# A change to a kernel

A Trainium2 kernel in Tile. Each change is traced through the code before it is run; then its result is given, and at the end why.

## The inputs

From the reference program:

~~~python
kernel_name = 'mk_adaln_d1_jaxref_r4_f38356'
_drawn_inputs = setup_inputs
def setup_inputs(seed: int=0):
    np.random.seed(seed)
    _w = jnp.asarray
    def _L0_attn_setup():
        import jax, jax.numpy as jnp
        import numpy as np
        HEADS = 16
        DIM_HEAD = 64
        SCALE = DIM_HEAD ** (-0.5)
        key = jax.random.key(seed)
        k1, k2, k3 = jax.random.split(key, 3)
        B, N, D = (4, 1024, 256)
        inner = HEADS * DIM_HEAD
        x = jax.random.normal(k1, (B, N, D), dtype=jnp.float32)
        w_qkv = jax.random.normal(k2, (D, 3 * inner), dtype=jnp.float32) * D ** (-0.5)
        w_out = jax.random.normal(k3, (inner, D), dtype=jnp.float32) * inner ** (-0.5)
        b_out = jnp.zeros((D,), dtype=jnp.float32)
        return {'x': x, 'w_qkv': w_qkv, 'w_out': w_out, 'b_out': b_out}
    _L0_attn_in = _L0_attn_setup()
    def _L0_ffn_setup():
        import jax, jax.numpy as jnp
        import numpy as np
        B, S, F, E, K = (4, 256, 256, 8, 2)
        H = 4 * F
        key = jax.random.key(seed)
        ks = jax.random.split(key, 7)
        def xavier(k, shape):
            fan_in, fan_out = (shape[-2], shape[-1])
            scale = jnp.sqrt(6.0 / (fan_in + fan_out))
            return jax.random.uniform(k, shape, jnp.float32, -scale, scale)
        return {'x': jax.random.normal(ks[0], (B, S, F), jnp.float32), 'Wg': xavier(ks[1], (F, E)), 'bg': jnp.zeros((E,), jnp.float32), 'W1': xavier(ks[2], (E, F, H)), 'b1': jnp.zeros((E, H), jnp.float32), 'W2': xavier(ks[3], (E, H, F)), 'b2': jnp.zeros((E, F), jnp.float32)}
    _L0_ffn_in = _L0_ffn_setup()
    _L0_c = _w((lambda *s: np.random.randn(*s).astype(np.float32) * 0.05)(1, 256))
    _L0_wmod = _w((lambda *s: np.random.randn(*s).astype(np.float32) * 0.05)(256, 6 * 256) * 256 ** (-0.5))
    _d = {'L0_attn_x': _L0_attn_in['x'], 'L0_attn_w_qkv': _L0_attn_in['w_qkv'], 'L0_attn_w_out': _L0_attn_in['w_out'], 'L0_attn_b_out': _L0_attn_in['b_out'], 'L0_ffn_Wg': _L0_ffn_in['Wg'], 'L0_ffn_bg': _L0_ffn_in['bg'], 'L0_ffn_W1': _L0_ffn_in['W1'], 'L0_ffn_b1': _L0_ffn_in['b1'], 'L0_ffn_W2': _L0_ffn_in['W2'], 'L0_ffn_b2': _L0_ffn_in['b2'], 'L0_c': _L0_c, 'L0_wmod': _L0_wmod}
    _x0 = _d['L0_attn_x']
    _d['L0_attn_x'] = jax.random.normal(jax.random.fold_in(jax.random.key(seed), 1), (1, 4096, 256), dtype=_x0.dtype)
    del _x0
    return _d
def setup_inputs(seed=0):
    import zlib
    import numpy as np
    out = dict(_drawn_inputs(seed))
    spreads = {'L0_attn_b_out': (0.0, 0.32),
     'L0_ffn_bg': (0.0, 0.504),
     'L0_ffn_b1': (0.0, 0.512),
     'L0_ffn_b2': (0.0, 0.417)}
    factors = {}
    for name, (base, spread) in spreads.items():
        noise = np.random.default_rng([zlib.crc32(name.encode()), seed]).standard_normal(out[name].shape)
        drawn = base * np.exp(spread * noise) if base else spread * noise
        out[name] = jnp.asarray(drawn.astype(out[name].dtype))
    for name, factor in factors.items():
        out[name] = (out[name] * factor).astype(out[name].dtype)
    return out
~~~

## The kernel

This version passes the check below. Parts that the changes do not touch are left out, as marked.

~~~python
from contextlib import ExitStack
from types import SimpleNamespace
import concourse.bass as bass
import concourse.tile as tile
from concourse import mybir
from concourse.masks import make_identity
from concourse._compat import with_exitstack
from concourse.ap import dram_disjoint_views
from concourse.bass import IndirectOffsetOnAxis, ds
FP = mybir.dt.float32
I32 = mybir.dt.int32
ENG = mybir.EngineType
AF = mybir.ActivationFunctionType
ALU = mybir.AluOpType
AX = mybir.AxisListType
P = 128
EPS = 1e-5
HEADS = 16
DH = 64
TPC = 4
BLK = 256
BT = BLK // P
class InOrder:
    def __init__(self, tc, engine):
        self.tc, self.engine, self.last = tc, engine, None
    def __getattr__(self, name):
        def call(*args, **kwargs):
            ins = getattr(self.engine, name)(*args, **kwargs)
            if self.last is not None:
# ... lines 30 to 32 left out
                self.tc.add_manual_dep(ins.ins, self.last.ins.name, order, reason="issue order")
# ... lines 34 to 53 left out
):
    nc = tc.nc
    dve, act, pool = (InOrder(tc, eng) for eng in (nc.vector, nc.scalar, nc.gpsimd))
    on = SimpleNamespace(pe=nc.tensor, dve=dve, act=nc.scalar, pool=nc.gpsimd, sp=nc.sync)
    _, N, D = x.shape
    INNER = HEADS * DH
    E, _, H = w1.shape
    KB = D // P
    HB = H // P
    PAIRS = HEADS // 2
    CH = TPC * P
    NCH = N // CH
    NT = N // P
    PPB = 4
# ... lines 68 to 80 stand in the diff
    ov = out[0].rearrange("(c p t) d -> c p t d", p=P, t=TPC)
    const = ctx.enter_context(tc.tile_pool(name="const", bufs=1))
    small = ctx.enter_context(tc.tile_pool(name="small", bufs=4))
    ident = const.tile([P, P], FP, tag="ident", name="ident")
    make_identity(nc, ident)
# ... lines 86 to 90 left out
    xs = [const.tile([P, TPC, D], FP, tag=f"x{i}", name=f"x{i}") for i in range(NCH)]
    hT = [const.tile([P, KB, CH], FP, tag=f"hT{i}", name=f"hT{i}") for i in range(NCH)]
    mv = const.tile([P, NT, 2], FP, tag="mv", name="mv")
    rstd = const.tile([P, NT], FP, tag="rstd", name="rstd")
# ... lines 95 to 97 left out
    weff = const.tile([P, KB, D + E], FP, tag="weff", name="weff")
    gate_w = const.tile([P, KB, 32], FP, tag="gate_w", name="gate_w")
    gate_c = const.tile([P, 2, 1, E], FP, tag="gate_c", name="gate_c")
    raw = const.tile([P, NT, E], FP, tag="raw", name="raw")
# ... lines 102 to 108 stand in the diff
    nc.gpsimd.memset(before, 1.0)
    nc.gpsimd.affine_select(
        before, before, pattern=[[1, P]], compare_op=ALU.is_gt, fill=0.0, base=0, channel_multiplier=-1
    )
    token = const.tile([P, NCH, TPC], I32, tag="token", name="token")
    nc.gpsimd.iota(token, pattern=[[CH, NCH], [1, TPC]], base=0, channel_multiplier=TPC)
    PADS = 1
    pad = const.tile([P, 1, PADS, ROW], FP, tag="pad", name="pad")
# ... lines 117 to 119 left out
    for lo, hi, base, step in (
        (0, EARLY, 0, 1),
        (EARLY, EARLY + PAIRED, 0, BT),
        (EARLY + PAIRED, NB, BT * PAIRED, 1),
        (NB, NB + E, 0, 1),
    ):
# ... lines 126 to 128 left out
    unit_no, exp_no = nums[:, :NB], nums[:, NB:]
# ... lines 130 to 136 left out
    region = const.tile([P, 1, E], FP, tag="region", name="region")
    nc.vector.tensor_scalar(region[:, 0, :], exp_no, float(N), None, ALU.mult)
    def transpose_chunk(pool, tag: str, src, i: int, col_scale: int, col_shift: int, plain):
        for kb in range(KB):
# ... lines 141 to 157 left out
    with tc.tile_pool(name="attn", bufs=1) as attn, tc.tile_pool(
        name="ps_w", bufs=2, space=bass.MemoryType.PSUM
    ) as ps_w:
        KA = NT - NCH
# ... lines 162 to 188 left out
        spare = qs_t[2].rearrange("p q w -> p (q w)")
# ... lines 190 to 197 left out
        wv = ka[0:KB]
        wvT = [ka[2 + z].rearrange("p (q f) -> p q f", f=D) for z in range(2)]
# ... lines 200 to 206 left out
        for half in range(2):
            cols = slice(half * 512, (half + 1) * 512)
# ... lines 209 to 221 left out
        nc.gpsimd.dma_start(bg_bc, bg.rearrange("(o e) -> o e", o=1).partition_broadcast(P))
        pads_v = routed.rearrange("(z g p r) w -> z p g (r w)", p=P, r=PADS, g=8)
        for z in range(E * N // (8 * P * PADS)):
# ... lines 225 to 231 stand in the diff
                nc.tensor.matmul(
                    pw[:, half * 512 : (half + 1) * 512],
                    hT[i][:, kb, t * P : (t + 1) * P],
                    w[:, kb, half * 512 : (half + 1) * 512],
# ... lines 236 to 238 left out
        with tc.tile_pool(name="ps_t", bufs=4, space=bass.MemoryType.PSUM) as ps_t:
# ... lines 240 to 411 left out
        with tc.tile_pool(name="ps_c", bufs=1, space=bass.MemoryType.PSUM) as ps_c:
            groups = [list(range(q, min(q + PPB, PAIRS))) for q in range(0, PAIRS, PPB)]
            pctx = [
                ps_c.tile([P, PPB, HW], FP, tag=f"c{g}", name=f"pctx{g}")
# ... lines 416 to 420 left out
            zeros = pad[0:1, 0, 0:1, :P]
            for acc in pctx:
                nc.tensor.matmul(
                    acc, zeros[:, 0, :], zeros[:, :, :HW].to_broadcast([1, PPB, HW]),
                    start=True, stop=False,
# ... lines 426 to 431 stand in the diff
            def exponents(s: int):
                n = order[s]
                ek = k_tile(n)
                qs, qv = split(s)
                pq = ps_w.tile([P, INNER], FP, tag="w", name="pq")
                for half in range(2):
# ... lines 438 to 444 left out
                act.activation(qv, qv, AF.Exp, scale=SCALE)
                (dve if s % 4 == 3 else pool).tensor_tensor(ek, ek, nk_bc, ALU.add)
                act.activation(ek, ek, AF.Exp)
            def softmax(s: int):
                _, qv = split(s)
# ... lines 450 to 456 stand in the diff
                    for j, q in enumerate(pairs):
                        for h in range(2):
                            nc.tensor.matmul(
                                pctx[g][h * DH : (h + 1) * DH, j, :],
                                ek[:, q * P + h * DH : q * P + (h + 1) * DH],
# ... lines 462 to 465 left out
            def after_context(s: int):
# ... lines 467 to 470 left out
                elif n < KB:
                    nc.sync.dma_start(wv[n], qkv_v[:, n, 2 * INNER :])
                elif n == 6:
                    nc.gpsimd.memset(ctxn, 0.0)
            nc.sync.dma_start(wo, w_out.rearrange("(q p) f -> p q f", p=P))
            for s in range(NT + LAG):
                if s < NT:
# ... lines 478 to 504 stand in the diff
                nc.vector.reciprocal(zr[:, q0 : q0 + nq, :], pctx[g][:, :nq, DH:HW])
                for hh in range(2):
                    r = slice(hh * DH, (hh + 1) * DH)
                    nc.vector.tensor_tensor(
                        ctxn[r, q0 : q0 + nq, r],
                        pctx[g][r, :nq, :DH],
# ... lines 511 to 524 left out
            for kb in range(KB):
                pw = ps_w.tile([P, D], FP, tag="w", name="pw")
                for q in range(PAIRS):
                    nc.tensor.matmul(
                        pw,
                        wvT[q // 4][:, q % 4, kb * P : (kb + 1) * P],
                        m_sb[q // 4][:, q % 4, :],
                        start=(q == 0),
                        stop=(q == PAIRS - 1),
# ... lines 534 to 541 stand in the diff
    lists = dram_disjoint_views(routed, 2 * NT)
    early_loads, later_sends = [], []
    def apart(ins, mine, others):
        for other in others:
            tc.declare_no_dep(
                ins.ins, other.ins, reason="the early blocks hold rows of the first chunks only"
            )
        mine.append(ins)
    residual_psum = ExitStack()
    ps_r = residual_psum.enter_context(
        tc.tile_pool(name="ps_r", bufs=3, space=bass.MemoryType.PSUM)
    )
    ps_s = residual_psum.enter_context(
# ... lines 555 to 574 stand in the diff
            for kb in range(KB):
                on.pe.transpose(
                    turned[:, fb, kb * P : (kb + 1) * P], weff[:, kb, fb * P : (fb + 1) * P], ident
                )
        weff_t = table.tile([P, KB, D], FP, tag="weff_t", name="weff_t")
        on.act.activation(weff_t, turned, AF.Identity)
        def rest():
            pw = ps_s.tile([P, KB, E], FP, tag="s", name="pwg")
            for kb in range(KB):
                for fb in range(KB):
                    on.pe.matmul(
                        pw[:, kb, :], weff_t[:, fb, kb * P : (kb + 1) * P], gate_w[:, fb, :E],
                        start=(fb == 0), stop=(fb == KB - 1),
                    )
# ... lines 589 to 619 stand in the diff
        def variance(self):
            t = self.tiles
            on.dve.tensor_scalar(rstd[:, t], mv[:, t, 1], EPS, None, ALU.add)
# ... lines 623 to 631 stand in the diff
    shift = table.tile([P, NT], FP, tag="shift", name="shift")
    def store(i: int):
# ... lines 634 to 642 stand in the diff
            self.n0, self.nt = chunks[0] * TPC, len(chunks) * TPC
            self.full = [P, self.nt, E]
        def per_token(self, name):
            return gate.tile([P, GT, 1], FP, tag=name, name=name)[:, : self.nt, :]
        def per_expert(self, name):
            return gate.tile([P, GT, E], FP, tag=name, name=name)[:, : self.nt, :]
        def first_greatest(self, hot, src, name):
            best = self.per_token(f"{name}_best")
            on.dve.tensor_reduce(best, src, AX.X, ALU.max)
            on.dve.tensor_tensor(hot, src, best.to_broadcast(self.full), ALU.is_equal)
# ... lines 653 to 672 stand in the diff
            self.prob = prob = self.per_expert("prob")
            on.dve.tensor_tensor(
                prob, raw[:, tiles, :], later[:, tiles, :] if added is None else added, ALU.add
            )
            on.dve.tensor_tensor(
                prob, prob, rstd[:, tiles].unsqueeze(2).to_broadcast(full), ALU.mult
            )
            on.dve.tensor_tensor(prob, prob, gate_c[:, 0].to_broadcast(full), ALU.add)
            top = self.per_token("top")
            on.dve.tensor_reduce(top, prob, AX.X, ALU.max)
            on.dve.tensor_tensor(prob, prob, top.to_broadcast(full), ALU.subtract)
        def power(self):
            on.act.activation(self.prob, self.prob, AF.Exp)
        def choose(self):
            full, prob = self.full, self.prob
            tot = self.per_token("tot")
# ... lines 689 to 699 stand in the diff
            self.first_greatest(self.hots[:, 1], rest, "hot2")
            self.both = self.per_expert("both")
            on.dve.tensor_tensor(self.both, self.hots[:, 0], self.hots[:, 1], ALU.add)
        def places(self):
            self.pp = psum_of("pp", GT, E)[:, : self.nt, :]
            on.pe.matmul(self.pp, before, self.both, start=True, stop=False)
            for t in range(self.nt - 1):
                on.pe.matmul(
                    self.pp[:, t + 1 :, :],
                    ones,
                    self.both[:, t : t + 1, :].to_broadcast([P, self.nt - 1 - t, E]),
                    start=False,
                    stop=False,
# ... lines 713 to 730 stand in the diff
            on.dve.tensor_tensor(seen[:, 0, :], seen[:, 0, :], self.here, ALU.add)
            of_hot = gate.tile([P, 2, GT, E], FP, tag="of_hot", name="of_hot")[:, :, :nt, :]
# ... lines 733 to 759 stand in the diff
        i = flat(f"{name}_i", dtype=I32)
        f = flat(f"{name}_f")
        on.dve.tensor_scalar(f, src, float(add), None, ALU.add)
        on.dve.tensor_copy(i, f)
        on.dve.tensor_scalar(i, i, shift, None, ALU.arith_shift_right)
        on.dve.tensor_copy(dst, i)
    def running(dst, src, name):
        wide = table.tile([P, E, E], FP, tag=f"{name}_w", name=f"{name}_w")
        on.dve.tensor_tensor(wide, src.unsqueeze(1).to_broadcast([P, E, E]), upto, ALU.mult)
        on.dve.tensor_reduce(dst, wide, AX.X, ALU.add)
    def counts(name):
        pn = psum_of(f"p{name}", 1, E)[:, 0, :]
        on.pe.matmul(pn, ones, seen[:, 0, :], start=True, stop=True)
# ... lines 773 to 779 stand in the diff
        def of(x):
            return x.unsqueeze(1).to_broadcast(wide)
        own = table.tile(wide, FP, tag=f"{name}_own", name=f"{name}_own")
        tmp = table.tile(wide, FP, tag=f"{name}_tmp", name=f"{name}_tmp")
        info = table.tile([P, 2, nb], FP, tag=f"{name}_info", name=f"{name}_info")
        on.dve.tensor_tensor(own, fb, of(lo), ALU.is_ge)
# ... lines 786 to 792 stand in the diff
        if kinds == 1:
            on.dve.tensor_copy(mine[:, b0 : b0 + nb, :], own)
        else:
            on.dve.tensor_tensor(
                mine[:, b0 : b0 + nb, :], own[:, :, :E], own[:, :, E:], ALU.add
            )
        of_expert = tmp[:, :, :E]
        on.dve.tensor_tensor(
            of_expert,
            mine[:, b0 : b0 + nb, :],
            exp_no.unsqueeze(1).to_broadcast([P, nb, E]),
            ALU.mult,
        )
        on.dve.tensor_reduce(info[:, 1, :], of_expert, AX.X, ALU.add)
        on.dve.tensor_copy(where[:, :, b0 : b0 + nb], info)
# ... lines 808 to 821 stand in the diff
        lo, hi, base = flat("lo2", 2 * E), flat("hi2", 2 * E), flat("base2", 2 * E)
        two, bottom = flat("two"), flat("bottom", 1)
        whole(units, cnt, 7, P - 1, "units")
        on.dve.tensor_tensor(units, units, taken[:, 0, :], ALU.subtract)
        whole(pairs, units, 1, 0, "pairs")
# ... lines 827 to 832 left out
        on.dve.tensor_scalar(hi[:, E:], hi[:, E:], bottom, None, ALU.add)
        on.dve.tensor_tensor(lo[:, E:], hi[:, E:], single, ALU.subtract)
        on.dve.scalar_tensor_tensor(
            base[:, :E], taken[:, 0, :], float(P), region[:, 0, :], ALU.mult, ALU.add
        )
# ... lines 838 to 887 stand in the diff
            where[0:1, 0, b : b + 1], engines=[ENG.SP], min_val=0, max_val=E * N - nt * P,
            skip_runtime_bounds_check_because=IN_RANGE,
        )
        e = nc.values_load(
# ... lines 892 to 898 stand in the diff
        xg = xpool.tile([P, BT, ROW], FP, tag="xg", name="xg")
        ins = on.sp.dma_start(
            xg[:, :nt, :], routed[ds(first, nt * P), :].rearrange("(j p) w -> p j w", p=P)
# ... lines 902 to 908 stand in the diff
        return xg, w1_sb, b1_sb, w2_sb, b2_sb
    def prepare(b: int, xg):
        nt = tiles_of(b)
        xT = bpool.tile([P, KB, BLK], FP, tag="xT", name="xT")
        for kb in range(KB):
# ... lines 914 to 918 left out
            on.act.activation(
                xT[:, kb, : nt * P], pt[:, : nt * P], AF.Identity,
                bias=mod_sb[:, 2, kb : kb + 1], scale=mod_sb[:, 3, kb : kb + 1],
            )
        return xT
    def weights_of(b: int, xg):
        nt = tiles_of(b)
        who = npool.tile([P, BT], I32, tag="who", name="who")
# ... lines 927 to 935 left out
    def hidden(b: int, xT, b1_sb, w1_sb):
        rows = tiles_of(b) * P
# ... lines 938 to 952 left out
    def project(b: int, gl, w2_sb, b2_sb, who, gs):
        ys = []
        for j in range(tiles_of(b)):
            py = ps_b.tile([P, D], FP, tag="b", name="py")
            for hb in range(HB):
                on.pe.matmul(
                    py,
                    gl[:, hb, j * P : (j + 1) * P],
                    w2_sb[:, hb, :],
                    start=(hb == 0),
                    stop=(hb == HB - 1),
                )
# ... lines 965 to 991 stand in the diff
                    tc.declare_no_dep(
                        ins.ins, other.ins, reason="a token is at most once among an expert's rows"
                    )
            done.append((j, ins))
    on.pe, on.dve, on.act, on.pool, on.sp = (
        InOrder(tc, e) for e in (nc.tensor, nc.vector, nc.scalar, nc.gpsimd, nc.sync)
    )
    def psum_of(name: str, *shape):
        if ps_a is None:
# ... lines 1001 to 1078 stand in the diff
    assert sorted(order_of) == list(range(NB))
    pending = None
    loads[1] = load(1)
    xT = prepare(0, loads[0][0])
    for s, b in enumerate(order_of):
        if s == EARLY:
            on.pe, on.dve, on.act, on.sp = nc.tensor, nc.vector, nc.scalar, nc.sync
        xg, w1_sb, b1_sb, w2_sb, b2_sb = loads.pop(b)
        if s + 2 < NB:
            loads[order_of[s + 2]] = load(order_of[s + 2])
        gl = hidden(b, xT, b1_sb, w1_sb)
        if s + 1 < NB:
            xT = prepare(order_of[s + 1], loads[order_of[s + 1]][0])
# ... lines 1092 to 1109 stand in the diff
]
_OUTS = [((1, 4096, 256), "float32")]
def kernel(**inputs):
# ... lines 1113 to 1119 left out
    for name in _INS:
        a = _np.ascontiguousarray(inputs[name])
        arrays[f"in_{name}_dram"] = a
        args.append(nc.dram_tensor(f"in_{name}_dram", a.shape, _mybir.dt.from_np(a.dtype), kind="ExternalInput").ap())
    for i, (shape, dtype) in enumerate(_OUTS):
        dt = _mybir.dt.from_np(_np.dtype(dtype))
        args.append(nc.dram_tensor(f"out_{i}_dram", shape, dt, kind="ExternalOutput").ap())
# ... lines 1127 to 1131 left out
~~~

## The check

Each version is built for the chip and then run in the instruction-level simulator with its race detector on. The run must end, and the outputs must be finite and agree with the reference within bounds. A version can fail by a data race, a semaphore race, a deadlock, NaN or inf, wrong values, a read of memory that it has not written, or a refusal by the build. The simulator fills memory that was never written with NaN and refuses most reads of bytes that still belong to an earlier tile. Tile gives a tile its slot at its first write; tiles of one tag take their slots in the order in which the code first writes them, while other ready work may be reordered; a deadlock over slots is found when the kernel is built.

## Change 1, to the kernel above

~~~diff
--- before.py
+++ after.py
@@ -68,13 +68,13 @@
     HW = DH + 1
     CW = 2 * HW
     SCALE = DH ** (-0.5)
-    FIRST = 2
-    EARLY = 9
+    FIRST = 3
+    EARLY = 5
     PAIRED = 27
     NB = EARLY + PAIRED + E
-    assert 2 * FIRST * CH - E * (P - 1) > (EARLY - 1) * P
-    assert 2 * N // P + E - 1 <= EARLY + 2 * PAIRED + E
-    GT = 2 * TPC
+    assert 2 * FIRST * CH - E * (BLK - 1) > (EARLY - 1) * BLK
+    assert 2 * N // P + E - 1 <= BT * (EARLY + PAIRED) + E
+    GT = 3 * TPC
     ROW = D + E + 8
     NOWHERE = 1 << 20
     xv = x[0].rearrange("(c p t) d -> c p t d", p=P, t=TPC)
@@ -102,7 +102,6 @@
     gab_bc = const.tile([P, D], FP, tag="gab_bc", name="gab_bc")
     bg_bc = const.tile([P, 1, E], FP, tag="bg_bc", name="bg_bc")
     routed = tc.dram_tile([E * N, ROW], FP, name="routed")
-    early_y = tc.dram_tile([(EARLY + 1) * P, D], FP, name="early_y")
     b1_d = tc.dram_tile([E, P, HB], FP, name="b1_d")
     b2_d = tc.dram_tile([E, D], FP, name="b2_d")
     before = const.tile([P, P], FP, tag="before", name="before")
@@ -225,7 +224,6 @@
             nc.sync.dma_start(
                 pads_v[z], pad.rearrange("p o r w -> p o (r w)").to_broadcast([P, 8, PADS * ROW])
             )
-        nc.sync.dma_start(early_y[EARLY * P :, :], pad[:, 0, 0, :D])
         def project_half(pw, n: int, half: int, w):
             i, t = divmod(n, TPC)
             for kb in range(KB):
@@ -426,6 +424,16 @@
                 )
             order = list(range(KA, NT)) + list(range(KA))
             LAG = 3
+            def turn_wv(q: int):
+                pv = ps_c.tile([P, 2, D], FP, tag="b", name="pv")
+                for j in range(2):
+                    for kb in range(KB):
+                        nc.tensor.transpose(
+                            pv[:, j, kb * P : (kb + 1) * P],
+                            wv[kb][:, (q + j) * P : (q + j + 1) * P],
+                            ident,
+                        )
+                nc.scalar.activation(wvT[q // 4][:, q % 4 : q % 4 + 2, :], pv, AF.Identity)
             def split(s: int):
                 qs = qs_t[s % NQ]
                 return qs, qs.rearrange("p q (h w) -> p q h w", w=HW)[:, :, :, :DH]
@@ -450,7 +458,7 @@
                 qsum = small.tile([P, PAIRS, 2, 1], FP, tag="qsum", name="qsum")
                 dve.tensor_reduce(qsum, qv, AX.X, ALU.add)
                 dve.reciprocal(qsum, qsum)
-                pool.tensor_tensor(qv, qv, qsum.to_broadcast([P, PAIRS, 2, DH]), ALU.mult)
+                (pool if s < NT - 2 else dve).tensor_tensor(qv, qv, qsum.to_broadcast([P, PAIRS, 2, DH]), ALU.mult)
             def add_context(s: int):
                 ek, qs = k_tile(order[s]), qs_t[s % NQ]
                 for g, pairs in enumerate(groups):
@@ -478,27 +486,16 @@
                     exponents(s)
                 if 1 <= s <= NT:
                     softmax(s - 1)
+                if s in (NT - 2, NT - 1, NT + 1, NT + 2):
+                    turn_wv({NT - 2: 0, NT - 1: 2, NT + 1: 4, NT + 2: 6}[s])
                 if s >= LAG:
                     add_context(s - LAG)
                     after_context(s - LAG)
-                    n = order[s - LAG]
-                    if n < KA and s % 2:
-                        i = n // 2
-                        if i < NCH:
-                            pool.tensor_tensor(
-                                xs[i], xs[i], gab_bc.unsqueeze(1).to_broadcast([P, TPC, D]), ALU.add
-                            )
-                    if n in (8, 10, 12, 14):
-                        q = n - 8
-                        pv = ps_c.tile([P, 2, D], FP, tag="b", name="pv")
-                        for j in range(2):
-                            for kb in range(KB):
-                                nc.tensor.transpose(
-                                    pv[:, j, kb * P : (kb + 1) * P],
-                                    wv[kb][:, (q + j) * P : (q + j + 1) * P],
-                                    ident,
-                                )
-                        nc.scalar.activation(wvT[q // 4][:, q % 4 : q % 4 + 2, :], pv, AF.Identity)
+                    i, rest = divmod(order[s - LAG], 3)
+                    if i < NCH and rest == 0:
+                        pool.tensor_tensor(
+                            xs[i], xs[i], gab_bc.unsqueeze(1).to_broadcast([P, TPC, D]), ALU.add
+                        )
             zr = small.tile([P, PAIRS, 1], FP, tag="zr", name="zr")
             for g, pairs in enumerate(groups):
                 nq, q0 = len(pairs), pairs[0]
@@ -534,8 +531,10 @@
                     )
                 nc.vector.tensor_tensor(weff[:, kb, :D], pw, ga_bc, ALU.mult)
     gate = ctx.enter_context(tc.tile_pool(name="gate", bufs=2))
+    rowpool = ctx.enter_context(tc.tile_pool(name="row", bufs=4))
     table = ctx.enter_context(tc.tile_pool(name="table", bufs=1))
-    wpool = ctx.enter_context(tc.tile_pool(name="experts", bufs=3))
+    w1_pool = ctx.enter_context(tc.tile_pool(name="w1", bufs=3))
+    w2_pool = ctx.enter_context(tc.tile_pool(name="w2", bufs=4))
     xpool = ctx.enter_context(tc.tile_pool(name="inputs", bufs=4))
     npool = ctx.enter_context(tc.tile_pool(name="numbers", bufs=10))
     bpool = ctx.enter_context(tc.tile_pool(name="block", bufs=2))
@@ -555,20 +554,19 @@
         tc.tile_pool(name="ps_s", bufs=2, space=bass.MemoryType.PSUM)
     )
     later = table.tile([P, NT, E], FP, tag="later", name="later")
-    def residual(i: int, cols: int):
-        pair = []
-        for t in range(TPC):
-            if t % 2 == 0:
-                pair.append(ps_r.tile([P, 2, 512], FP, tag="r", name="po"))
+    def residual(i: int, half: int, cols: int):
+        po = ps_r.tile([P, 2, 512], FP, tag="r", name="po")
+        for z in range(2):
+            t = 2 * half + z
             for kb in range(KB):
                 on.pe.matmul(
-                    pair[-1][:, t % 2, :cols],
+                    po[:, z, :cols],
                     hT[i][:, kb, t * P : (t + 1) * P],
                     weff[:, kb, :cols],
                     start=(kb == 0),
                     stop=(kb == KB - 1),
                 )
-        return pair
+        return po
     def attention_logits():
         turned = ps_s.tile([P, KB, D], FP, tag="s", name="turned")
         for fb in range(KB):
@@ -589,31 +587,35 @@
             on.dve.tensor_copy(weff[:, :, D:], pw)
         return rest
     def first_logits():
-        pl = ps_s.tile([P, FIRST * TPC, E], FP, tag="s", name="pl")
-        for n in range(FIRST * TPC):
-            i, t = divmod(n, TPC)
+        pl = ps_s.tile([P, TPC, E], FP, tag="s", name="pl")
+        for t in range(TPC):
             for kb in range(KB):
                 on.pe.matmul(
-                    pl[:, n, :], hT[i][:, kb, t * P : (t + 1) * P], weff[:, kb, D:],
+                    pl[:, t, :], hT[0][:, kb, t * P : (t + 1) * P], weff[:, kb, D:],
                     start=(kb == 0), stop=(kb == KB - 1),
                 )
         return pl
     def parked(i: int):
         return hT[i].rearrange("p kb (z d) -> p (kb z) d", d=D)
+    def keep_logits(i: int, half: int, po):
+        n = i * TPC + 2 * half
+        on.act.activation(later[:, n : n + 2, :], po[:, :, D : D + E], AF.Identity)
     def park(i: int):
-        for h, po in enumerate(residual(i, D + E)):
-            n = i * TPC + 2 * h
-            on.act.activation(parked(i)[:, 2 * h : 2 * h + 2, :], po[:, :, :D], AF.Identity)
-            on.act.activation(later[:, n : n + 2, :], po[:, :, D : D + E], AF.Identity)
-    def add(i: int, pair=None):
-        if pair is None:
-            on.dve.tensor_tensor(xs[i], xs[i], parked(i), ALU.add)
-        else:
-            for h, po in enumerate(pair):
-                two = xs[i][:, 2 * h : 2 * h + 2, :]
-                on.dve.tensor_tensor(two, two, po[:, :, :D], ALU.add)
+        for half in range(2):
+            po = residual(i, half, D + E)
+            on.act.activation(
+                parked(i)[:, 2 * half : 2 * half + 2, :], po[:, :, :D], AF.Identity
+            )
+            keep_logits(i, half, po)
+    def add_half(i: int, half: int, po):
+        two = xs[i][:, 2 * half : 2 * half + 2, :]
+        on.dve.tensor_tensor(two, two, po[:, :, :D], ALU.add)
+    def chunk_stats(i: int):
         for t in range(TPC):
             stats(i, t)
+    def add(i: int):
+        on.dve.tensor_tensor(xs[i], xs[i], parked(i), ALU.add)
+        chunk_stats(i)
     class Norm:
         def __init__(self, *chunks):
             self.tiles = slice(chunks[0] * TPC, (chunks[-1] + 1) * TPC)
@@ -623,9 +625,29 @@
         def root(self):
             t = self.tiles
             on.act.activation(rstd[:, t], rstd[:, t], AF.Sqrt)
+        def iterate(self):
+            v, y = mv[:, self.tiles, 1], rstd[:, self.tiles]
+            bits = [
+                table.tile([P, NT], I32, tag=f"bits{z}", name=f"bits{z}")[:, self.tiles]
+                for z in range(2)
+            ]
+            var, z = (x.bitcast(FP) for x in bits)
+            on.dve.tensor_scalar(var, v, EPS, None, ALU.add)
+            on.dve.tensor_scalar(bits[1], bits[0], 1, None, ALU.arith_shift_right)
+            on.dve.tensor_scalar(
+                y.bitcast(I32), bits[1], -1.0, float(0x5F3759DF), ALU.mult, ALU.add
+            )
+            for _ in range(4):
+                on.dve.tensor_tensor(z, y, y, ALU.mult)
+                on.dve.scalar_tensor_tensor(z, z, -0.5, var, ALU.mult, ALU.mult)
+                on.dve.scalar_tensor_tensor(y, z, 1.5, y, ALU.add, ALU.mult)
+            self.shifts()
         def finish(self):
             t = self.tiles
             on.dve.reciprocal(rstd[:, t], rstd[:, t])
+            self.shifts()
+        def shifts(self):
+            t = self.tiles
             on.dve.scalar_tensor_tensor(
                 shift[:, t], mv[:, t, 0], -1.0, rstd[:, t], ALU.mult, ALU.mult
             )
@@ -634,9 +656,6 @@
         on.sp.dma_start(ov[i], xs[i])
     seen = table.tile([P, 1, E], FP, tag="seen", name="seen")
     nc.vector.memset(seen, 0.0)
-    NF = FIRST * TPC
-    early_hots = table.tile([P, 2, NF, E], FP, tag="early_hots", name="early_hots")
-    early_dest = table.tile([P, 2, NF, 1], FP, tag="early_dest", name="early_dest")
     class Route:
         def __init__(self, *chunks):
             self.chunks = chunks
@@ -653,20 +672,22 @@
             on.dve.tensor_tensor(hot, hot, rank.to_broadcast(self.full), ALU.mult)
             on.dve.tensor_reduce(best, hot, AX.X, ALU.max)
             on.dve.tensor_tensor(hot, hot, best.to_broadcast(self.full), ALU.is_equal)
-        def rows(self):
-            self.row = gate.tile([P, GT, ROW], FP, tag="row", name="row")[:, : self.nt, :]
-            for c, i in enumerate(self.chunks):
-                rows = self.row[:, c * TPC : (c + 1) * TPC, :]
+        def begin_rows(self):
+            self.row = []
+            for i in self.chunks:
+                row = rowpool.tile([P, TPC, ROW], FP, tag="row", name="row")
                 on.pool.tensor_copy(
-                    rows[:, :, D + E :].bitcast(I32),
+                    row[:, :, D + E :].bitcast(I32),
                     token[:, i, :].unsqueeze(2).to_broadcast([P, TPC, ROW - D - E]),
                 )
-                for t in range(TPC):
-                    n = i * TPC + t
-                    on.act.activation(
-                        rows[:, t, :D], xs[i][:, t, :], AF.Identity,
-                        bias=shift[:, n : n + 1], scale=rstd[:, n : n + 1],
-                    )
+                self.row.append(row)
+        def rows(self, c: int = 0):
+            for t in range(TPC):
+                n = self.n0 + c * TPC + t
+                on.act.activation(
+                    self.row[c][:, t, :D], xs[self.chunks[c]][:, t, :], AF.Identity,
+                    bias=shift[:, n : n + 1], scale=rstd[:, n : n + 1],
+                )
         def distances(self, added=None):
             full = self.full
             tiles = slice(self.n0, self.n0 + self.nt)
@@ -689,11 +710,7 @@
             on.dve.tensor_reduce(tot, prob, AX.X, ALU.add)
             on.dve.reciprocal(tot, tot)
             on.dve.tensor_tensor(prob, prob, tot.to_broadcast(full), ALU.mult)
-            if self.n0 < FIRST * TPC:
-                self.hots = early_hots[:, :, self.n0 : self.n0 + self.nt, :]
-            else:
-                self.hots = gate.tile([P, 2, GT, E], FP, tag="hots", name="hots")
-                self.hots = self.hots[:, :, : self.nt, :]
+            self.hots = gate.tile([P, 2, GT, E], FP, tag="hots", name="hots")[:, :, : self.nt, :]
             self.first_greatest(self.hots[:, 0], prob, "hot1")
             rest = self.per_expert("rest")
             on.dve.scalar_tensor_tensor(rest, self.hots[:, 0], -4.0, prob, ALU.mult, ALU.add)
@@ -713,18 +730,23 @@
                 )
             on.pe.matmul(self.pp, ones, seen.to_broadcast(self.full), start=False, stop=True)
         def weigh(self):
-            sel = self.row[:, :, D : D + E]
+            sel = self.prob
             tot = self.per_token("tot2")
             on.dve.tensor_tensor(sel, self.prob, self.both, ALU.mult)
             on.dve.tensor_reduce(tot, sel, AX.X, ALU.add)
             on.dve.tensor_scalar(tot, tot, 1e-8, None, ALU.add)
             on.dve.reciprocal(tot, tot)
-            on.dve.tensor_tensor(sel, sel, tot.to_broadcast(self.full), ALU.mult)
+            for c, row in enumerate(self.row):
+                tiles = slice(c * TPC, (c + 1) * TPC)
+                on.dve.tensor_tensor(
+                    row[:, :, D : D + E], sel[:, tiles, :],
+                    tot[:, tiles, :].to_broadcast([P, TPC, E]), ALU.mult,
+                )
             self.here = gate.tile([P, E], FP, tag="here", name="here")
             on.dve.tensor_reduce(
                 self.here, self.both.rearrange("p t e -> p e t"), AX.X, ALU.add
             )
-        def send(self):
+        def aim(self):
             nt = self.nt
             place = self.per_expert("place")
             on.dve.tensor_tensor(place, self.pp, region.to_broadcast(self.full), ALU.add)
@@ -733,27 +755,29 @@
             on.dve.tensor_tensor(
                 of_hot, self.hots, place.unsqueeze(1).to_broadcast([P, 2, nt, E]), ALU.mult
             )
-            if self.n0 < FIRST * TPC:
-                dest = early_dest[:, :, self.n0 : self.n0 + nt, :]
-            else:
-                dest = gate.tile([P, 2, GT, 1], FP, tag="dest", name="dest")[:, :, :nt, :]
+            dest = gate.tile([P, 2, GT, 1], FP, tag="dest", name="dest")[:, :, :nt, :]
             on.dve.tensor_reduce(dest, of_hot, AX.X, ALU.add)
-            dest_i = gate.tile([P, 2, GT], I32, tag="dest_i", name="dest_i")[:, :, :nt]
-            on.dve.tensor_copy(dest_i, dest[:, :, :, 0])
-            for t in range(nt):
+            self.dest = gate.tile([P, 2, GT], I32, tag="dest_i", name="dest_i")[:, :, :nt]
+            on.dve.tensor_copy(self.dest, dest[:, :, :, 0])
+        def send(self, *which):
+            for t in [c * TPC + t for c in which for t in range(TPC)]:
                 for k in range(2):
                     ins = on.pool.indirect_dma_start(
                         lists[(self.n0 + t) * 2 + k],
-                        IndirectOffsetOnAxis(ap=dest_i[:, k, t : t + 1], axis=0),
-                        self.row[:, t, :],
+                        IndirectOffsetOnAxis(ap=self.dest[:, k, t : t + 1], axis=0),
+                        self.row[t // TPC][:, t % TPC, :],
                         None,
                     )
                     if self.chunks[0] >= FIRST:
                         apart(ins, later_sends, early_loads)
+        def rest(self):
+            self.places()
+            self.weigh()
+            self.aim()
+            self.send(*range(len(self.chunks)))
     mine = table.tile([P, NB, E], FP, tag="mine", name="mine")
     where = table.tile([P, 2, NB], I32, tag="where", name="where")
     taken = table.tile([P, 1, E], FP, tag="taken", name="taken")
-    early_lo = table.tile([P, 1, E], FP, tag="early_lo", name="early_lo")
     def flat(name, n=E, dtype=FP):
         return table.tile([P, n], dtype, tag=name, name=name)
     def whole(dst, src, shift: int, add: int, name):
@@ -773,7 +797,7 @@
         cnt = flat(name)
         on.dve.tensor_copy(cnt, pn)
         return cnt
-    def lookup(b0: int, nb: int, first, lo, hi, base, kinds: int, name):
+    def lookup(b0: int, nb: int, first, lo, hi, base, rows: int, kinds: int, name):
         K = kinds * E
         wide = [P, nb, K]
         fb = first.unsqueeze(2).to_broadcast(wide)
@@ -786,7 +810,7 @@
         on.dve.tensor_tensor(tmp, fb, of(hi), ALU.is_lt)
         on.dve.tensor_tensor(own, own, tmp, ALU.mult)
         on.dve.tensor_tensor(tmp, fb, of(lo), ALU.subtract)
-        on.dve.tensor_scalar(tmp, tmp, float(P), None, ALU.mult)
+        on.dve.tensor_scalar(tmp, tmp, float(rows), None, ALU.mult)
         on.dve.tensor_tensor(tmp, tmp, of(base), ALU.add)
         on.dve.tensor_tensor(tmp, tmp, own, ALU.mult)
         on.dve.tensor_reduce(info[:, 0, :], tmp, AX.X, ALU.add)
@@ -808,14 +832,14 @@
     def early_table():
         cnt = counts("cnt1")
         nfull, lo, hi = flat("nfull"), flat("lo1"), flat("hi1")
-        whole(nfull, cnt, 7, 0, "nfull")
+        whole(nfull, cnt, 8, 0, "nfull")
         running(hi, nfull, "hi1")
         on.dve.tensor_tensor(lo, hi, nfull, ALU.subtract)
         on.dve.tensor_scalar(lo, lo, float(EARLY), None, ALU.min)
         on.dve.tensor_scalar(hi, hi, float(EARLY), None, ALU.min)
         on.dve.tensor_tensor(taken[:, 0, :], hi, lo, ALU.subtract)
-        on.dve.tensor_copy(early_lo[:, 0, :], lo)
-        lookup(0, EARLY, unit_no[:, :EARLY], lo, hi, region[:, 0, :], 1, "t1")
+        on.dve.tensor_scalar(taken[:, 0, :], taken[:, 0, :], float(BT), None, ALU.mult)
+        lookup(0, EARLY, unit_no[:, :EARLY], lo, hi, region[:, 0, :], BLK, 1, "t1")
     def late_table():
         cnt = counts("cnt2")
         units, pairs, single = flat("units"), flat("pairs"), flat("single")
@@ -838,50 +862,13 @@
         on.dve.scalar_tensor_tensor(
             base[:, E:], two, float(P), base[:, :E], ALU.mult, ALU.add
         )
-        lookup(EARLY, NB - EARLY, unit_no[:, EARLY:NB], lo, hi, base, 2, "t2")
-    early_i = table.tile([P, 2, NF], I32, tag="early_i", name="early_i")
-    def early_places():
-        full = [P, 2, NF, E]
-        wide = gate.tile(full, FP, tag="of_hot", name="early_w")
-        end, shift = (
-            table.tile([P, 2, NF, 1], FP, tag=f"early_{x}", name=f"early_{x}") for x in "es"
-        )
-        limit = table.tile([P, 1, E], FP, tag="limit", name="limit")
-        start = table.tile([P, 1, E], FP, tag="start", name="start")
-        on.dve.scalar_tensor_tensor(limit, taken, float(P), region, ALU.mult, ALU.add)
-        on.dve.scalar_tensor_tensor(start, early_lo, float(-P), region, ALU.mult, ALU.add)
-        for x, of in ((end, limit), (shift, start)):
-            on.dve.tensor_tensor(
-                wide, early_hots, of.unsqueeze(1).to_broadcast(full), ALU.mult
-            )
-            on.dve.tensor_reduce(x, wide, AX.X, ALU.add)
-        on.dve.tensor_tensor(end, early_dest, end, ALU.is_lt)
-        on.dve.tensor_tensor(shift, early_dest, shift, ALU.subtract)
-        on.dve.scalar_tensor_tensor(shift, shift, float(-EARLY * P), end, ALU.add, ALU.mult)
-        on.dve.tensor_scalar(shift, shift, float(EARLY * P), None, ALU.add)
-        on.dve.tensor_copy(early_i, shift[:, :, :, 0])
-    def early_got(c: int, k: int):
-        return parked(FIRST + 2 * c + k)
-    def early_gather(c: int, k: int):
-        for t in range(TPC):
-            on.pool.indirect_dma_start(
-                early_got(c, k)[:, t, :], None, early_y,
-                IndirectOffsetOnAxis(ap=early_i[:, k, c * TPC + t : c * TPC + t + 1], axis=0),
-            )
-    def early_sum(c: int):
-        on.pool.tensor_tensor(early_got(c, 0), early_got(c, 0), early_got(c, 1), ALU.add)
-    def early_add(c: int):
-        on.pool.dma_start(xs[c], ov[c])
-        on.pool.tensor_tensor(xs[c], xs[c], early_got(c, 0), ALU.add)
-        on.pool.dma_start(ov[c], xs[c])
+        lookup(EARLY, NB - EARLY, unit_no[:, EARLY:NB], lo, hi, base, P, 2, "t2")
     w1_v = w1.rearrange("e (kb p) h -> e p kb h", p=P)
     w2_v = w2.rearrange("e (hb p) f -> e p hb f", p=P)
     IN_RANGE = "the table holds rows and experts that exist"
-    accs = [table.tile([P, BT, D], FP, tag=f"acc{z}", name=f"acc{z}") for z in range(2)]
-    for acc in accs:
-        nc.gpsimd.memset(acc, 0.0)
+    accs = [parked(0)[:, BT * z : BT * (z + 1), :] for z in range(2)]
     def tiles_of(b: int):
-        return BT if EARLY <= b < EARLY + PAIRED else 1
+        return BT if b < EARLY + PAIRED else 1
     def load(b: int):
         nt = tiles_of(b)
         first = nc.values_load(
@@ -892,7 +879,7 @@
             where[0:1, 1, b : b + 1], engines=[ENG.SP], min_val=0, max_val=E - 1,
             skip_runtime_bounds_check_because=IN_RANGE,
         )
-        w1_sb = wpool.tile([P, KB, H], FP, tag="w1", name="w1_sb")
+        w1_sb = w1_pool.tile([P, KB, H], FP, tag="w1", name="w1_sb")
         on.sp.dma_start(w1_sb, w1_v[ds(e, 1)].squeeze(0))
         b1_sb = xpool.tile([P, HB], FP, tag="b1", name="b1_sb")
         on.sp.dma_start(b1_sb, b1_d[ds(e, 1)].squeeze(0))
@@ -902,7 +889,7 @@
         )
         if b < EARLY:
             apart(ins, early_loads, later_sends)
-        w2_sb = wpool.tile([P, HB, D], FP, tag="w2", name="w2_sb")
+        w2_sb = w2_pool.tile([P, HB, D], FP, tag="w2", name="w2_sb")
         on.sp.dma_start(w2_sb, w2_v[ds(e, 1)].squeeze(0))
         b2_sb = xpool.tile([P, D], FP, tag="b2", name="b2_sb")
         on.sp.dma_start(b2_sb, b2_d[ds(e, 1)].squeeze(0).partition_broadcast(P))
@@ -965,27 +952,26 @@
             y = xpool.tile([P, D], FP, tag=f"y{j}", name="y")
             on.dve.scalar_tensor_tensor(y, py, gs[:, j : j + 1], gb_bc, ALU.mult, ALU.mult)
             on.dve.scalar_tensor_tensor(y, b2_sb, gs[:, j : j + 1], y, ALU.mult, ALU.add)
-            if b < EARLY:
-                on.sp.dma_start(early_y[b * P : (b + 1) * P, :], y)
             ys.append(y)
         return ys
     n_added = 0
-    def add_to_out(ys, who):
+    def add_to_out(b: int, ys, who):
         nonlocal n_added
         acc = accs[n_added % len(accs)]
         n_added += 1
+        rows = FIRST * TPC * P if b < EARLY else N
         done = []
         for j in range(len(ys)):
             ins = on.pool.indirect_dma_start(
-                acc[:, j, :], None, out[0], IndirectOffsetOnAxis(ap=who[:, j : j + 1], axis=0),
-                bounds_check=N - 1, oob_is_err=False,
+                acc[:, j, :], None, out[0, :rows], IndirectOffsetOnAxis(ap=who[:, j : j + 1], axis=0),
+                bounds_check=rows - 1, oob_is_err=False,
             )
             done.append((j, ins))
         for j, y in enumerate(ys):
             on.pool.tensor_tensor(acc[:, j, :], acc[:, j, :], y, ALU.add)
             ins = on.pool.indirect_dma_start(
-                out[0], IndirectOffsetOnAxis(ap=who[:, j : j + 1], axis=0), acc[:, j, :], None,
-                bounds_check=N - 1, oob_is_err=False,
+                out[0, :rows], IndirectOffsetOnAxis(ap=who[:, j : j + 1], axis=0), acc[:, j, :], None,
+                bounds_check=rows - 1, oob_is_err=False,
             )
             for i, other in done:
                 if i != j:
@@ -1001,78 +987,73 @@
             return ps_s.tile([P, *shape], FP, tag="s", name=name)
         return ps_a.tile([P, *shape], FP, tag="a", name=name)
     def table_for(func):
-        on.act.activation(spare, spare, func)
-    spare = table.tile([P, 1], FP, tag="spare", name="spare")
+        on.act.activation(spare[:, 1:], spare[:, :1], func)
+    spare = table.tile([P, 2], FP, tag="spare", name="spare")
     nc.vector.memset(spare, 1.0)
     ps_a = None
-    first, second = Route(0), Route(1)
-    n0, n1, n23, n47 = Norm(0), Norm(1), Norm(2, 3), Norm(4, 5, 6, 7)
+    routes = [Route(0), Route(1), Route(2), Route(3, 4), Route(5, 6, 7)]
+    norms = [Norm(*r.chunks) for r in routes]
     table_for(AF.Sqrt)
     more_columns = attention_logits()
-    po0 = residual(0, D)
-    more_columns()
-    po1 = residual(1, D)
-    add(0, po0)
-    n0.variance()
-    n0.root()
+    for half in range(2):
+        po = residual(0, half, D)
+        if half == 0:
+            more_columns()
+        add_half(0, half, po)
+    second = [residual(1, half, D + E) for half in range(2)]
     pl = first_logits()
-    add(1, po1)
-    n1.variance()
-    n1.root()
-    table_for(AF.Exp)
-    n0.finish()
-    n1.finish()
-    first.distances(pl[:, :TPC, :])
-    first.power()
-    first.rows()
-    second.distances(pl[:, TPC:, :])
-    second.power()
-    park(2)
-    second.rows()
-    first.choose()
-    first.places()
-    first.weigh()
-    first.send()
-    park(3)
-    second.choose()
-    second.places()
-    second.weigh()
-    second.send()
+    chunk_stats(0)
+    for i, (r, norm) in enumerate(zip(routes[:FIRST], norms)):
+        norm.variance()
+        norm.root()
+        table_for(AF.Exp)
+        norm.finish()
+        r.distances(pl if i == 0 else None)
+        r.begin_rows()
+        r.power()
+        r.rows()
+        if i == 0:
+            for half in range(2):
+                add_half(1, half, second[half])
+                keep_logits(1, half, second[half])
+        park(i + 2)
+        r.choose()
+        r.rest()
+        store(i)
+        if i == 0:
+            chunk_stats(1)
+        elif i == 1:
+            add(2)
     early_table()
-    for i in range(4, NCH):
+    for i in range(FIRST + 2, NCH):
         park(i)
     loads = {0: load(0)}
-    r23, r45, r67 = Route(2, 3), Route(4, 5), Route(6, 7)
-    add(2)
+    r34, norm = routes[3], norms[3]
     add(3)
-    n23.variance()
-    n23.root()
-    n23.finish()
+    add(4)
+    norm.variance()
+    norm.root()
     table_for(AF.Exp)
-    r23.distances()
-    r23.power()
-    r23.rows()
+    norm.finish()
+    r34.distances()
+    r34.begin_rows()
+    r34.power()
+    r34.rows(0)
+    r34.rows(1)
+    r34.choose()
+    r34.rest()
     residual_psum.close()
     ps_a = ctx.enter_context(tc.tile_pool(name="ps_a", bufs=5, space=bass.MemoryType.PSUM))
     ps_b = ctx.enter_context(tc.tile_pool(name="ps_b", bufs=3, space=bass.MemoryType.PSUM))
+    last = routes[4]
     steps = {
-        (0, 1): [r23.choose, r23.places, r23.weigh, r23.send],
-        (0, 2): [lambda: add(4), lambda: add(5)],
-        (1, 2): [lambda: add(6), lambda: add(7), n47.variance],
-        (2, 1): [n47.root, n47.finish],
-        (2, 2): [r45.distances, r67.distances, r45.rows],
-        (3, 1): [r45.power, r67.power, r45.choose, r45.places, r45.weigh, r45.send],
-        (3, 2): [r67.rows],
-        (4, 1): [r67.choose, r67.places, r67.weigh, r67.send],
-        (5, 1): [late_table],
-        (6, 2): [early_places] + [lambda i=i: store(i) for i in range(0, 4)],
-        (7, 2): [lambda i=i: store(i) for i in range(4, NCH)],
+        (0, 1): [lambda i=i: add(i) for i in last.chunks] + [norms[4].iterate, last.distances],
+        (1, 1): [last.power, last.begin_rows, lambda: last.rows(0), lambda: last.rows(1), last.choose],
+        (1, 2): [last.places, last.weigh, last.aim, lambda: last.send(0, 1)],
+        (2, 1): [lambda: last.rows(2), lambda: last.send(2), late_table],
+        (2, 2): [lambda: store(3), lambda: store(4)],
+        (3, 2): [lambda: store(5), lambda: store(6), lambda: store(7)],
     }
-    for z in range(4):
-        steps[EARLY + 2 + z, 3] = [lambda z=z: early_gather(*divmod(z, 2))]
-    for c in range(FIRST):
-        steps[EARLY + 6 + c, 3] = [lambda c=c: early_sum(c)]
-        steps[EARLY + 8 + 4 * c, 3] = [lambda c=c: early_add(c)]
     order_of = list(range(EARLY)) + list(range(EARLY, EARLY + 3))
     for j in range(E):
         order_of += [EARLY + 3 + 3 * j + z for z in range(3)] + [EARLY + PAIRED + j]
@@ -1092,18 +1073,13 @@
         for step in steps.get((s, 1), []):
             step()
         who, gs = weights_of(b, xg)
-        if pending is not None:
-            ys = project(*pending)
-            for step in steps.get((s, 2), []):
-                step()
-            if pending[0] >= EARLY:
-                add_to_out(ys, pending[-2])
-        for step in steps.get((s, 2), []) if pending is None else []:
+        ys = project(*pending) if pending is not None else None
+        for step in steps.get((s, 2), []):
             step()
-        for step in steps.get((s, 3), []):
-            step()
+        if ys is not None:
+            add_to_out(pending[0], ys, pending[-2])
         pending = (b, gl, w2_sb, b2_sb, who, gs)
-    add_to_out(project(*pending), pending[-2])
+    add_to_out(pending[0], project(*pending), pending[-2])
 _INS = [
     "L0_attn_x", "L0_attn_w_qkv", "L0_attn_w_out", "L0_attn_b_out", "L0_ffn_Wg", "L0_ffn_bg",
     "L0_ffn_W1", "L0_ffn_b1", "L0_ffn_W2", "L0_ffn_b2", "L0_c", "L0_wmod",
~~~

### Trace

1. The diff by hunk.
   - Constants: `FIRST` 3, `EARLY` 5, the first assert in units of `BLK`, `GT` 12.
   - `early_y` and its pad DMA go.
   - `turn_wv` is split out (PSUM tag "b") and moves to s = 30, 31, 33, 34; two last softmax products move to DVE; the `xs += gab_bc` adds move.
   - Pools: `rowpool` with 4 bufs, `w1_pool` with 3, `w2_pool` with 4.
   - `residual` works per half chunk; `first_logits` covers chunk 0 only; `keep_logits`, `add_half` and `chunk_stats` are new.
   - `Norm.iterate` computes an inverse root on DVE.
   - `Route`: rows per chunk, weights in `prob`, `send` split into `aim` and `send`.
   - `lookup` takes `rows`; `early_table` counts 256-row blocks; the early gather functions go.
   - `accs` become views of `hT[0]`; `tiles_of` gives 2 for early blocks.
   - `add_to_out` limits early blocks to `out[0, :rows]`; the main schedule and `steps` are rewritten.

2. Constants. 2·3·512 − 8·255 = 1032 > 4·256 = 1024, so the first three chunks always hold at least 5 full 256-row blocks. 64 + 7 = 71 ≤ 2·32 + 8 = 72. NB = 40. `order_of` has 5 + 3 + 8·4 = 40 entries; the paired part ends at 8 + 21 + 2 = 31 and the singles run 32..39, so its assert holds.

3. Table units. Early: `whole(nfull, cnt, 8, 0, ...)` floors by 256, `lo` and `hi` are clipped to 5, and the row is region + (b − lo)·256 through `rows` = BLK. `taken` is then multiplied by BT, giving 128-row units. Late code subtracts `taken` from 128-row `units` and forms `base` as taken·P + region. Both sides agree, and late `rows` is P.

4. Could an early load overlap a later send whose dependency is waived? Waived sends have `self.chunks[0] >= FIRST`: routes (3,4) and (5,6,7). Early blocks end at floor(cnt1/256)·256 rows of an expert, with `seen` counted after routes 0..2. Later places start at cnt1 or above, because `places` adds `seen`. The bytes are disjoint. The loads are issued after the sends of routes 0..2, whose dependency stays.

5. Late loads: block 5 is loaded at s = 3. `late_table` is in step (2,1), after `last.send(2)`, and (1,2) held `last.send(0, 1)`. All sends and the table therefore precede the first late load in the code. `where[:, :, 5:]` is written before it is read.

6. Output. Is a row added to before its residual is stored? `store(0..2)` sit in the first loop, before any block. Early tokens are below 3·512 = 1536 = `rows`, since chunk c holds tokens 512c..512c+511. Stores 3..7 are at s = 2 and 3; block 5 is first added at s = 6, when `pending[0]` is 5. Gather and scatter of successive blocks name overlapping ranges of `out`, so Tile orders them. Inside one block the waived pairs have i != j, one expert and distinct tokens; an early block of two tiles is also one expert.

7. `accs` without memset. `hT[0]` is [P, 2, 512], viewed as [P, 4, 256]; the two views take planes 0..1 and 2..3. It was written as transposed input, so skipped padding rows hold finite leftovers, and those rows are dropped by `bounds_check` in the scatter. `park` runs on 2..7 only, and the last readers of `hT[0]` are `residual(0, ...)` and `first_logits`, both on tracked tiles. No unwritten byte is read.

8. Attention moves. `wv[n]` loads after context n = 0, 1, that is s = 11, 12; `wvT` overlays `ka[2]` and `ka[3]`, last used at s = 13 and 14. The turns start at s = 30, and the last, s = 34, is the last trip of `range(NT + LAG)`. All four q pairs are written before the `pw` matmuls. pv is 2·256·4 = 2048 bytes, one bank. The bias adds: `divmod(n, 3)` with remainder 0 gives n = 0, 3, ..., 21, i = 0..7 once each; n = 24, 27, 30 give i ≥ 8 and do nothing. The DVE multiply has SBUF operands and the same shapes.

9. PSUM tag "r", three slots of two banks. Chunk 0 halves take slots 0 and 1; `second` takes 2 and 0. Slot 0 is freed by `add_half(0, 0)`, ahead of it on DVE. `park(2)` takes 1 and 2; slot 2 needs `add_half(1, 0)` and `keep_logits(1, 0)`, both issued before `park(2)`, and DVE reaches `add_half(1, 0)` before `choose`. Then 0, 1 for `park(3)`, freed by ACT work issued earlier. Could PE's `places` wait behind a `park` that waits for DVE after `choose`? No: each needed release stands earlier in the code. Tag "s": turned, pwg, pl, pp and the count tile of `early_table` alternate over two slots, and `pl` is consumed by `distances` before pp of route 1 takes its slot. Banks: 6 + 2, later 5 + 3.

10. Logits: route 0 uses `pl` [P, 4, E] for four tiles. Chunk 1's `later[:, 4:8]` comes from `keep_logits` at i = 0; chunks 2..7 from `park`. Statistics: chunk 1 at the end of i = 0, chunk 2 by `add(2)` at i = 1 after `park(2)` at i = 0; 3 and 4 before `norm.variance`; 5..7 in step (0,1) before `iterate`. Nothing is read early.

11. `iterate`. `bits[0]` is filled through its FP view, shifted by 1 as int32, then multiplied by −1 and added to 0x5F3759DF. The Trainium skill says the DVE computes in fp32 with integers exact only below 2^24, so the seed loses low bits, about 64 units at 2^30. That is far inside the seed's own error, and four Newton steps, y·(1.5 − 0.5·var·y²), remove it. `self.shifts()` follows, so `shift` is set for chunks 5..7.

12. Rows. Slots: routes 0, 1, 2 take 0, 1, 2; route (3,4) takes 3 and 0; the last takes 1, 2, 3. Each reuse waits for sends issued earlier on Pool, which stays in order, so no cycle. Columns 0..255 come from `rows`, 256..263 from `weigh`, and the tail from `begin_rows`. `rows(2)` precedes `send(2)`. `prob` is overwritten with prob·both, and nothing printed reads the old value later.

13. Weights: `load(s + 2)` precedes `hidden(s)`, so w1 holds s, s+1, s+2: 3 slots. w2 lasts to `project` one trip later: s−1..s+2, 4 slots. No slot cycle arises.

14. Space: w2 adds 8192 bytes; `accs` remove 4096 and the early tables over 1 KiB; rows are equal (4·4352 = 2·8704). `GT` adds a couple of KiB in `gate`. Net growth is about 5 KiB, and the total cannot be formed because several tiles stand in left-out lines.

15. Names: no printed use of `early_lo`, `early_dest`, `NF` or `wpool` remains. At `s == EARLY` the engines become unordered; the last step key is (3,2), so no route work is affected.

16. Weighing. No fault was found in bytes, order or values. The riskiest new access is the early scatter into `out[0, :rows]` beside stores 3..7; `rows = FIRST * TPC * P if b < EARLY else N` closes it, with the 1032 > 1024 assert behind the waived sends. The remaining doubts are the SBUF total and the integer bit trick in the builder. The forecast is a pass.

Verdict before the run: it passes the check (chance of passing: 79 in 100).

### Result

The version passed the check.

## Why change 1 passed

A near version read memory that it had not written, or went out of bounds:

~~~text
RuntimeError: Attempt to read data for sbuf tensor row_2909 (id: 320) accessed memory that's potentially conflicting with
  - row_2575 (line 681, id: 265)
~~~

From that version to this one (the hunks that bear on the fault; 4 others are left out):

~~~diff
--- before.py
+++ after.py
@@ -763,6 +760,6 @@
             self.dest = gate.tile([P, 2, GT], I32, tag="dest_i", name="dest_i")[:, :, :nt]
             on.dve.tensor_copy(self.dest, dest[:, :, :, 0])
-        def send(self):
-            for t in range(self.nt):
+        def send(self, *which):
+            for t in [c * TPC + t for c in which for t in range(TPC)]:
                 for k in range(2):
                     ins = on.pool.indirect_dma_start(
@@ -778,5 +775,5 @@
             self.weigh()
             self.aim()
-            self.send()
+            self.send(*range(len(self.chunks)))
     mine = table.tile([P, NB, E], FP, tag="mine", name="mine")
     where = table.tile([P, 2, NB], I32, tag="where", name="where")
@@ -1056,6 +1050,6 @@
         (0, 1): [lambda i=i: add(i) for i in last.chunks] + [norms[4].iterate, last.distances],
         (1, 1): [last.power, last.begin_rows, lambda: last.rows(0), lambda: last.rows(1), last.choose],
-        (1, 2): [last.rest],
-        (2, 1): [lambda: last.rows(2), late_table],
+        (1, 2): [last.places, last.weigh, last.aim, lambda: last.send(0, 1)],
+        (2, 1): [lambda: last.rows(2), lambda: last.send(2), late_table],
         (2, 2): [lambda: store(3), lambda: store(4)],
         (3, 2): [lambda: store(5), lambda: store(6), lambda: store(7)],
~~~

The easiest place to break is the row tile of chunk 7. `begin_rows` gives it a slot by writing only the tail; `weigh` adds the eight weight columns; columns 0 to 255 come only from `rows(2)`, which is in step (2, 1). Its send must therefore come after that. The passing version splits the send: `last.send(0, 1)` in (1, 2), then `lambda: last.rows(2), lambda: last.send(2)` in (2, 1), with `late_table` still behind both.

The near version had `[last.rest]` in (1, 2). Its `send` ran `for t in range(self.nt)`, all 12 tiles, so chunk 7's four tiles were sent one trip before `rows(2)`. With four slots, that third row tile takes the slot of chunk 3's row tile. The message fits: a `row` tile was read where an earlier `row` tile's bytes still stood. That `row_2909` is chunk 7's tile and `row_2575` chunk 3's is likely; the message does not name the chunks.

The rule comes from the stated check and the message: the simulator refuses most reads of bytes that still belong to an earlier tile, this read of a `row` tile among them. In straight code without a manual dependency program order decides, since Tile then orders a read only after writes that precede it in the code.

On a chip. No chip run of this version is shown, and a pass in the simulator leaves that open.

The trace in hindsight. The forecast was right. Step 12 decided it: it lists the writer of each column range and then states "`rows(2)` precedes `send(2)`", the order the near version lacked. Step 16 named the early scatter as riskiest, although the near run failed at the row tile.

False words: step 14, "the early tables over 1 KiB": the removed tiles sum to 864 bytes (512 + 64 + 64 + 128 + 64 + 32). Step 15, "the engines become unordered": `on.pool` is not in that assignment and stays `InOrder`. Step 9, "freed by ACT work issued earlier": slot 0 held the second half of `second`, so `park(3)` also waits for `add_half(1, 1, ...)` on DVE, which stands earlier in the code. None of these alters the outcome.

Step 8 rests on left-out lines for `k_tile`, and step 14's space total could not be formed. The pass settles the SBUF total and the builder's acceptance of the bit trick in `iterate`.

To carry over. When a tile's writes are spread over several scheduled steps, list the writer of every column range and check that each stands in the code before the send of that tile, above all when one call sends several tiles at once.
